# A change to a kernel

A Trainium2 kernel in raw Bass for eight cores. Each change is traced through the code before it is run; then its result is given, and at the end why.

## The inputs

From the reference program:

~~~python
kernel_name = 'mk_conv_preact_d4_conv_nhwc256_r4_4f69e1'
~~~

The reference program's inputs, by name, type and shape, before any split over the cores:

~~~text
x: float32 [2, 64, 64, 64]
L0_conv_kernel: float32 [3, 3, 2, 32, 64]
L0_conv_bias: float32 [64]
L1_conv_W: float32 [64, 64]
L2_conv_W: float32 [64, 64]
L3_conv_W_in: float32 [256, 64]
L3_conv_conv_w: float32 [128, 1, 4]
L3_conv_conv_b: float32 [128]
L3_conv_W_out: float32 [64, 128]
~~~

## The kernel

This version passes the check below. Parts that the changes do not touch are left out, as marked.

~~~python
from contextlib import ExitStack
import concourse.bass as bass
from concourse import mybir
F32 = mybir.dt.float32
F16 = mybir.dt.float16
U32 = mybir.dt.uint32
ALU = mybir.AluOpType
ACT = mybir.ActivationFunctionType
CORES = 8
B, IMG, C = 2, 64, 64
SHARES = CORES // B
T = IMG * IMG
HALVES = 2
HC = HALVES * C
HT = T // HALVES
HROWS = IMG // HALVES
QT = T // SHARES
SEAMS = SHARES
CTX = C // 2
LAYERS = 2
BANK = 512
CHUNKS = HT // BANK
TILES = T // 128
HTILES = HT // 128
DI = 128
TAPS = 4
GN_EPS = 1e-5
SIM_EPS = 1e-12
XN_SCALE = 256.0
P_SCALE = 2.0 ** 14
RELU_SCALE = P_SCALE ** 0.5 / XN_SCALE ** 2
T_SCALE = 16.0
EXPONENT = 0x7F800000
STEP_TILES = 4
GROUPS = T // BANK
PCOLS = STEP_TILES * BANK
COLUMNS = 2
QUAD = 32
QUADS = 128 // QUAD
def blocks_in_order():
    order = []
    for g in range(0, GROUPS, COLUMNS):
        own = range(g, g + COLUMNS)
        inner = [(a, q) for a in own for q in own if q <= a]
        if g:
            inner.sort(key=lambda block: block[0] == block[1])
            order += inner + [(a, q) for a in range(g + COLUMNS, GROUPS) for q in own]
        else:
            order += [(a, q) for q in own for a in range(q, CHUNKS)]
            order += [(a, q) for a in range(CHUNKS, GROUPS) for q in own]
    return order
BLOCKS = blocks_in_order()
STEPS = len(BLOCKS)
QUARTERED = [step for step, (a, g) in enumerate(BLOCKS) if a == g and COLUMNS <= g < GROUPS - COLUMNS]
TURNED = [step for step, (a, g) in enumerate(BLOCKS) if a != g or step in QUARTERED]
HALF_BANK = BANK // 2
HALF_TILES = STEP_TILES // 2
QUARTER = HALF_TILES * HALF_BANK
QUARTERED_COLS = PCOLS - QUARTER
AHEAD, MORE_AHEAD = 2, 3
TURN_LAG = 2
R_SLOTS, P_SLOTS, Q_SLOTS, TURN_SLOTS = 3, 4, 3, 4
PAIRS = (0, 2)
Y_BANKS, Z_BANKS = (4, 5), (6, 7)
PARTIALS = [(g, a) for g in range(0, GROUPS, COLUMNS) for a in range(g + COLUMNS, GROUPS)]
def is_turned(step):
    return step in TURNED
def columns_of(step, tile):
    return HALF_BANK if step in QUARTERED and tile < HALF_TILES else BANK
def tiles_of(weights, step, e):
    if step not in QUARTERED:
        return weights[:, e * 2 * BANK:(e + 1) * 2 * BANK].rearrange("p (z c n) -> p z c n", z=HALF_TILES, c=2)
    if e == 0:
        return weights[:, 0:QUARTER].rearrange("p (z c n) -> p z c n", z=HALF_TILES, c=1)
    return weights[:, QUARTER:QUARTERED_COLS].rearrange("p (c z n) -> p z c n", z=HALF_TILES, c=2)
def made_cols(step):
    return slice(0, QUARTERED_COLS if step in QUARTERED else PCOLS)
def turned_before(step):
    return sum(k < step for k in TURNED)
def similar_until(step):
    return min(step + AHEAD + (step >= MORE_AHEAD), STEPS - 1) + 1
def squared_by_dve(step):
    return step == 0
def steps_done(kind, layer, step, others=False):
    return sum((kind(i) != others) * (layer + (i <= step)) for i in range(STEPS))
def partial_of(step):
    a, g = BLOCKS[step]
    first = g - g % COLUMNS
    return PARTIALS.index((first, a)) if a >= first + COLUMNS else None
def sum_order():
    order = []
    for step in range(STEPS + TURN_LAG):
        if is_turned(step - TURN_LAG):
            a, g = BLOCKS[step - TURN_LAG]
            n = partial_of(step - TURN_LAG)
            order.append(("turned", step - TURN_LAG, ("y", a) if n is None else ("z", n)))
        if step < STEPS:
            order.append(("direct", step, ("y", BLOCKS[step][1])))
    return order
SUMS = sum_order()
FIRST_SUM = {to: (kind, step) for kind, step, to in reversed(SUMS)}
LAST_SUM = {to: (kind, step) for kind, step, to in SUMS}
EMPTIED = [[] for _ in range(STEPS)]
for kind, step, to in SUMS:
    if LAST_SUM[to] == (kind, step):
        EMPTIED[min(step + (TURN_LAG if kind == "turned" else 0) + 1, STEPS - 1)].append(to)
def group_of(to):
    return PARTIALS[to[1]][1] if to[0] == "z" else to[1]
LAST_TO = ("y", GROUPS - 1)
LAST_BANKS = (Y_BANKS[(GROUPS - 1) % len(Y_BANKS)], PAIRS[0])
LAST_ADDED = {group_of(to): to for added in EMPTIED for to in added}
FIRST_KEYS = {a: step for step, (a, g) in reversed(list(enumerate(BLOCKS)))}
FIRST_QUERIES = {g: step for step, (a, g) in reversed(list(enumerate(BLOCKS)))}
NORMED = (3, 2, 0, 1)
VALUES_ORDER = (3, 2, 0, 1)
SQUARED_BY_ACT = (slice(0, BANK), slice(BANK, 2 * BANK), slice(2 * BANK, 2 * BANK + BANK // 2))
SQUARED_BY_DVE = (slice(3 * BANK, HT), slice(2 * BANK + BANK // 2, 3 * BANK))
LOW_AHEAD_OF_POOL = 2
SPREAD_PLACES = ((4, 0), (0, 0), (4, 1), (4, 2))
SPREAD_TOGETHER = (2, 3)
def spread_place(i, tile):
    first, at = SPREAD_PLACES[i]
    return first + tile, slice(at * 128, (at + 1) * 128)
VBATCH = 4
VALUE_BATCHES = HTILES // VBATCH
ROWS = BANK // IMG
LEAD = TAPS
STRIP_ROWS = HROWS + 2
TAP_ROWS = {0: 0, 2: CTX, 1: 2 * CTX}
CENTRE_ROW = 3 * CTX
NORM_PACK = 4
LAST_ROW = (HTILES // NORM_PACK - 1) * HALVES
CONST_WIDTHS = (128, HC, 128, LAST_ROW + 32, SEAMS)
START_WARM = 13
STRIPS_SHARED = 2
PLACED_WIDTHS = (3 * C, LAYERS * HC, 1)
WARM_PRODUCTS = ((0, 8), (10, 3), (6, 8), (10, 12))
OWN = 4
PIECE = QT // OWN
def half_of(h):
    return slice(h * C, (h + 1) * C)
def chunk(n):
    return slice(n * BANK, (n + 1) * BANK)
SHARED_COLS = [chunk(n) for n in range(CHUNKS - 1)] + [
    slice(HT - BANK, HT - BANK // 2), slice(HT - BANK // 2, HT)]
WITHIN_HALVES = (slice(0, BANK // 2), slice(BANK // 2, BANK))
SPARE_BANK = 5
def conv_bank(n, within):
    return SPARE_BANK if n == CHUNKS - 1 and within.start >= BANK // 2 else n
def own_piece(n):
    return slice(n * PIECE, (n + 1) * PIECE)
def strip_part(n):
    return 0 if n == 0 else n * ROWS + 2, (n + 1) * ROWS + 2
STRIP_INNER = slice(1, IMG - 1)
STRIP_EDGES = (
# ... lines 156 to 159 left out
class Chain:
    def __init__(self, eng, sem):
        self.eng, self.sem, self.n = eng, sem, 0
    def link(self, ins):
        self.n += 1
        ins.then_inc(self.sem, 1)
        self.eng.wait_ge(self.sem, self.n)
def build(nc, x, x_strips, constants, placed_weights, w_in, dw_w, dw_b, w_out, out):
    with ExitStack() as ctx:
        def sb(name, shape, dt=F32):
            return ctx.enter_context(nc.sbuf_tensor(name, shape, dt))
        def sem(name):
            return ctx.enter_context(nc.semaphore(name))
        X = sb("X", [HC, HT])
        Xn = sb("Xn", [HC, HT])
        Hn, Hsq = sb("Hn", [HC, HT]), sb("Hsq", [HC, HT])
        XS = sb("XS", [128, T], F16)
        XR = sb("XR", [128, T], F16)
        consts = sb("consts", [128, sum(CONST_WIDTHS)])
        starts = [sum(CONST_WIDTHS[:i]) for i in range(len(CONST_WIDTHS))]
        ident, quad_mean, strip_mean, tile_rows, mask = (
            consts[:, a:a + n] for a, n in zip(starts, CONST_WIDTHS))
# ... lines 182 to 184 left out
        w_diag = placed[:, 3 * C:3 * C + LAYERS * HC].rearrange("p (l n) -> p l n", n=HC)
        conv_bias = placed[:, 3 * C + LAYERS * HC:]
        conv_seam = sb("conv_seam", [128, 2, SEAMS, C])
        w_sq = sb("w_sq", [HC, LAYERS, HC])
        w_pow = sb("w_pow", [HC, LAYERS, HC])
        w_scaled = sb("w_scaled", [HC, LAYERS, HC])
        y_unscale = sb("y_unscale", [HC, LAYERS])
# ... lines 192 to 210 left out
        dev2 = sb("dev2", [HC, 1])
        eps, unread = sb("eps", [HC, 1]), sb("unread", [HC, 1])
        gvar = sb("gvar", [HC, 1])
        gstd = sb("gstd", [HC, 1])
        rstd0 = sb("rstd0", [HC, 1])
        newton = sb("newton", [HC, 1])
        rhalf = sb("rhalf", [HC, 1])
# ... lines 218 to 221 left out
        n2, nrm, nrt, inv = (sb(n, [128, 128]) for n in ("n2", "nrm", "nrt", "inv"))
        TW = sb("TW", [128, HALVES, HTILES, C])
# ... lines 224 to 232 left out
        before = sb("before", [HC, TAPS - 1])
# ... lines 234 to 236 left out
        Yg = [Hsq[:, own_piece(n)] for n in range(OWN)]
        PS = ctx.enter_context(nc.psum_tensor("PS", [128, 8, BANK], F32))
        def value_sums(v):
            return PS[:, v, :].rearrange("p (k h d) -> p h k d", h=HALVES, d=C)
        consts_loaded, placed_loaded, ssm_w_loaded = (
            sem(n) for n in ("consts_loaded", "placed_loaded", "ssm_w_loaded"))
        x_loaded = [sem(f"x_loaded{n}") for n in range(CHUNKS)]
# ... lines 244 to 246 left out
        dve_step = sem("dve_step")
        wsq_ready, wnorm_ready, wstd_in, wstd_ready, wscaled_ready = (
            sem(n) for n in ("wsq_ready", "wnorm_ready", "wstd_in", "wstd_ready", "wscaled_ready"))
        wgate_ready, gate_lo_ready = sem("wgate_ready"), sem("gate_lo_ready")
        wtaps_ready, wtapsT_ready, w_last_ready = sem("wtaps_ready"), sem("wtapsT_ready"), sem("w_last_ready")
        stats_ready, gmean_ready, dev2_ready, gvar_ready, std_ready, norm_ready = (
            sem(n) for n in ("stats_ready", "gmean_ready", "dev2_ready", "gvar_ready", "std_ready", "norm_ready"))
        strip_dve_ready, strip_act_ready, conv_ready, x_updated = (
            sem(n) for n in ("strip_dve_ready", "strip_act_ready", "conv_ready", "x_updated"))
        h_ready, hsq_ready, hsq_dve_ready, n2_ready, n2max_ready, nrm_ready, inv_ready = (
            sem(n) for n in ("h_ready", "hsq_ready", "hsq_dve_ready", "n2_ready", "n2max_ready", "nrm_ready", "inv_ready"))
        bc_ready, xn_ready = sem("bc_ready"), sem("xn_ready")
        hi_ready = [sem(f"hi{h}_ready") for h in range(HALVES)]
        lo_ready = [sem(f"lo{h}_ready") for h in range(HALVES)]
        first_hi_crossed, first_lo_crossed = sem("first_hi_crossed"), sem("first_lo_crossed")
        keys_moved = [sem(f"keys{i}_moved") for i in range(CHUNKS)]
        queries_moved = [None] + [sem(f"queries{i}_moved") for i in range(1, GROUPS)]
        t_ready, tw_ready = sem("t_ready"), sem("tw_ready")
# ... lines 265 to 269 left out
        def wait_squared(eng, layer, step):
            if squared_by_dve(step):
                eng.wait_ge(whole_ready, steps_done(squared_by_dve, layer, step))
            else:
                eng.wait_ge(sq_done, steps_done(squared_by_dve, layer, step, others=True))
        def nth_turned(layer, step):
            return layer * len(TURNED) + turned_before(step)
        def wait_turned(eng, n):
            eng.wait_ge(turned[n % TURN_SLOTS], 16 * QUADS * (n // TURN_SLOTS + 1))
        def wait_weights_used(eng, layer, step):
            if is_turned(step):
                eng.wait_ge(quads_turned, nth_turned(layer, step) + 1)
            eng.wait_ge(pv_done, layer * STEPS + step + 1)
        def wait_summed(eng, layer, to):
            kind, step = LAST_SUM[to]
            if kind == "turned":
                eng.wait_ge(turned_used, nth_turned(layer, step) + 1)
            else:
                eng.wait_ge(pv_done, layer * STEPS + step + 1)
# ... lines 289 to 295 left out
        def _(sp):
# ... lines 297 to 308 left out
            for layer in range(LAYERS):
# ... lines 310 to 314 left out
                for i in range(CHUNKS):
                    cols = chunk(CHUNKS + i)
                    sp.wait_ge(hi_ready[1], layer * CHUNKS + i + 1)
                    sp.dma_start(XS[0:C, cols], XR[C:HC, cols]).then_inc(keys_moved[i], 16)
                    sp.wait_ge(lo_ready[1], layer * CHUNKS + i + 1)
                    sp.dma_start(XR[0:C, cols], XS[C:HC, cols]).then_inc(queries_moved[CHUNKS + i], 16)
                for step in TURNED:
                    n = nth_turned(layer, step)
# ... lines 323 to 336 left out
        def _(pool):
# ... lines 338 to 347 left out
            for side, ky in enumerate((0, 2)):
                for k in range(SEAMS):
                    nc.gpsimd.tensor_tensor(conv_seam[:, side, k, :], conv_w[:, ky, :],
                                            mask[:, k:k + 1].to_broadcast([128, C]), ALU.mult).then_inc(seam_w_ready, 1)
            nc.gpsimd.tensor_tensor(w_sq[:], w_diag, w_diag, ALU.mult).then_inc(wsq_ready, 1)
            rows = half_of(1)
            for layer in range(LAYERS):
                pool.wait_ge(lo_ready[0], layer * CHUNKS + LOW_AHEAD_OF_POOL)
                for i in range(CHUNKS):
                    cols, at = chunk(i), chunk(CHUNKS + i)
                    pool.wait_ge(xn_ready, layer * CHUNKS + i + 1)
                    one = ones[rows, 0:1].to_broadcast([C, BANK])
                    nc.gpsimd.tensor_tensor(XR[rows, at], Xn[rows, cols], one, ALU.mult).then_inc(hi_ready[1], 1)
                    pool.wait_ge(hi_ready[1], layer * CHUNKS + i + 1)
                    nc.gpsimd.tensor_tensor(XS[rows, at], Xn[rows, cols], XR[rows, at], ALU.subtract).then_inc(
                        lo_ready[1], 1)
            other = half_of(1)
# ... lines 365 to 373 left out
        def _(act):
            def group_std(done):
                act.wait_ge(gmean_ready, done)
                nc.scalar.activation(dev2[:], PS[:, 6, 0:1], ACT.Square, bias=mv[:, 0:1], scale=-1.0).then_inc(dev2_ready, 1)
                act.wait_ge(gvar_ready, done)
                nc.scalar.activation(gstd[:], PS[:, 4, 0:1], ACT.Sqrt, bias=eps[:]).then_inc(std_ready, 1)
            act.wait_ge(eps_ready, 1)
            nc.scalar.activation(unread[:], eps[:], ACT.Sqrt)
            group_std(1)
            act.wait_ge(norm_ready, 1)
            for n in range(CHUNKS):
# ... lines 385 to 388 left out
                    ins = nc.scalar.activation(part, part, ACT.Identity, bias=nshift[:], scale=rstd[:])
                ins.then_inc(strip_act_ready, 1)
            act.wait_ge(wstd_in, 1)
            nc.scalar.activation(w_pow[:], w_pow[:], ACT.Sqrt).then_inc(wstd_ready, 1)
            for layer in range(LAYERS):
                if layer == 1:
                    act.wait_ge(wtapsT_ready, 1)
# ... lines 396 to 402 left out
                for cols in SQUARED_BY_ACT:
                    nc.scalar.activation(Hsq[:, cols], X[:, cols], ACT.Square, bias=nshift[:],
                                         scale=rstd[:]).then_inc(hsq_ready, 1)
                for n, v in enumerate(VALUES_ORDER):
                    if n == 1:
                        act.wait_ge(n2max_ready, layer + 1)
                        nc.scalar.activation(nrm[:], n2[:], ACT.Sqrt).then_inc(nrm_ready, 1)
                    act.wait_ge(t_ready, layer * VALUE_BATCHES + n + 1)
                    nc.scalar.activation(TW[:, :, v * VBATCH:(v + 1) * VBATCH, :], value_sums(v), ACT.Copy).then_inc(
                        tw_ready, 1)
                def high_part(i):
                    act.wait_ge(xn_ready, layer * CHUNKS + i + 1)
                    cols = chunk(i)
                    nc.scalar.activation(XS[0:C, cols], Xn[0:C, cols], ACT.Copy).then_inc(hi_ready[0], 1)
                    if i == 0:
                        nc.scalar.activation(XR[C:HC, cols], Xn[0:C, cols], ACT.Copy).then_inc(first_hi_crossed, 1)
                def relu(step, parts=range(2)):
                    at = layer * STEPS + step
                    if at >= R_SLOTS:
                        wait_squared(act, *divmod(at - R_SLOTS, STEPS))
                    for e in parts:
                        bank = PAIRS[(at * 2 + e) % len(PAIRS)]
                        act.wait_ge(s_ready, at * 2 + e + 1)
                        cols = columns_of(step, e * HALF_TILES)
                        nc.scalar.activation(tiles_of(Rr[at % R_SLOTS], step, e),
                                             PS[:, bank:bank + 2, 0:cols].rearrange("p z (c n) -> p z c n", n=HALF_BANK),
                                             ACT.Relu, scale=RELU_SCALE).then_inc(relu_done, 1)
                def square(step):
                    at = layer * STEPS + step
                    act.wait_ge(relu_done, at * 2 + 2)
                    if at >= P_SLOTS:
                        wait_weights_used(act, *divmod(at - P_SLOTS, STEPS))
                    cols = made_cols(step)
                    nc.scalar.activation(Pp[at % P_SLOTS][:, cols], Rr[at % R_SLOTS][:, cols], ACT.Square).then_inc(sq_done, 1)
                for i in range(CHUNKS - 1):
                    high_part(i)
                relu(0, [0])
                high_part(CHUNKS - 1)
                relu(0, [1])
                for step in range(STEPS):
                    if step + 1 < STEPS:
# ... lines 444 to 450 left out
            for n in range(OWN):
                nc.scalar.activation(seq[C:2 * C, LEAD + n * PIECE:LEAD + (n + 1) * PIECE], X[own, own_piece(n)],
                                     ACT.Identity, bias=nshift[own, :], scale=rstd[own, :]).then_inc(seq_second_ready, 1)
            for n in range(OWN):
                act.wait_ge(uz_ready, n + 1)
# ... lines 456 to 459 left out
        def _(dve):
            link = Chain(dve, dve_step).link
            nc.vector.memset(eps[:], GN_EPS).then_inc(eps_ready, 1)
            for n in range(CHUNKS):
                dve.wait_ge(x_loaded[n], 16)
                ins = nc.vector.bn_stats(bn[:, n, :], X[:, chunk(n)])
            link(ins)
            def group_norm(done, mean_column=0, entries=len(SHARED_COLS)):
                nc.vector.bn_aggr(mv[:], bn[:, 0:entries, :].rearrange("p n s -> p (n s)")).then_inc(stats_ready, 1)
                dve.wait_ge(dev2_ready, done)
                nc.vector.tensor_copy(gmean[:], PS[:, 6, mean_column:mean_column + 1])
                dve.wait_ge(std_ready, done)
                nc.vector.reciprocal(rstd0[:], gstd[:])
                link(nc.vector.tensor_scalar(gvar[:], PS[:, 4, 0:1], GN_EPS, None, ALU.add))
                nc.vector.scalar_tensor_tensor(out=newton[:], in0=rstd0[:], scalar=rstd0[:, 0:1], in1=gvar[:],
                                               op0=ALU.mult, op1=ALU.mult)
                nc.vector.tensor_scalar(rhalf[:], rstd0[:], -0.5, None, ALU.mult)
# ... lines 477 to 480 left out
                nc.vector.scalar_tensor_tensor(out=nshift[:], in0=newton[:], scalar=-3.0, in1=mhalf[:],
                                               op0=ALU.add, op1=ALU.mult).then_inc(norm_ready, 1)
            def normalised(out_, in_, rows):
                return nc.vector.tensor_scalar(out_, in_, gmean[rows, 0:1], rstd[rows, 0:1], ALU.subtract, ALU.mult)
            def normalise_strips(n):
                dve.wait_ge(strip_loaded[n], 16)
                first, end = strip_part(n)
                if n < STRIPS_SHARED:
                    part = strip[0][:, first:end, STRIP_INNER]
                    normalised(part, part, slice(0, HC))
                for rows, edge in STRIP_EDGES:
                    part = strips[rows, :, first:end, edge]
                    ins = normalised(part, part, rows)
                ins.then_inc(strip_dve_ready, 1)
            def add_conv(n, cols):
                within = slice(cols.start - n * BANK, cols.stop - n * BANK)
                nc.vector.scalar_tensor_tensor(out=X[:, cols], in0=PS[:, conv_bank(n, within), within],
                                               scalar=conv_bias, in1=X[:, cols], op0=ALU.add,
                                               op1=ALU.add).then_inc(x_updated, 1)
            def scale_value_weights():
                flat = "p l n -> p (l n)"
                dve.wait_ge(wnorm_ready, 1)
                nc.vector.tensor_scalar(w_pow[:].rearrange(flat), PS[:, 4, 0:LAYERS * HC], 1e-30, None,
                                        ALU.max).then_inc(wstd_in, 1)
                dve.wait_ge(wstd_ready, 1)
                bits = w_pow[:].rearrange(flat).bitcast(U32)
                link(nc.vector.tensor_scalar(bits, bits, EXPONENT, None, ALU.bitwise_and))
                mirrored = w_sq[:].rearrange(flat).bitcast(U32)
                link(nc.vector.tensor_scalar(mirrored, bits, EXPONENT, None, ALU.bitwise_xor))
                nc.vector.scalar_tensor_tensor(out=w_scaled[:], in0=w_diag, scalar=T_SCALE / 2, in1=w_sq[:],
                                               op0=ALU.mult, op1=ALU.mult).then_inc(wscaled_ready, 1)
            def output_scales():
                dve.wait_ge(wscaled_ready, 1)
                for l in range(LAYERS):
                    ins = nc.vector.scalar_tensor_tensor(out=w_sq[:, l, :], in0=w_pow[:, l, :],
                                                         scalar=1.0 / (T_SCALE * P_SCALE), in1=ident,
                                                         op0=ALU.mult, op1=ALU.mult)
                link(ins)
                link(nc.vector.tensor_reduce(out=y_unscale[:], in_=w_sq[:], axis=mybir.AxisListType.X, op=ALU.add))
            def last_weights():
                dve.wait_ge(ssm_w_loaded, 16 * 4)
                for i in range(TAPS):
                    ins = nc.vector.tensor_scalar(w_taps_nat[:, i, :], w_in_nat[:, 0, :], dw[:, TAPS - 1 - i:TAPS - i], None,
                                                  ALU.mult)
                ins.then_inc(wtaps_ready, 1)
                gate = w_in_nat[:, 1, :]
                link(nc.vector.scalar_tensor_tensor(out=gate_abs[:], in0=gate, scalar=-1.0, in1=gate, op0=ALU.mult,
                                                    op1=ALU.max))
                link(nc.vector.tensor_reduce(out=gate_max[:], in_=gate_abs[:], axis=mybir.AxisListType.X, op=ALU.max))
                link(nc.vector.tensor_scalar(gate_pow[:], gate_max[:], 1e-30, None, ALU.max))
                bits = gate_pow[:].bitcast(U32)
                link(nc.vector.tensor_scalar(bits, bits, EXPONENT, None, ALU.bitwise_and))
                link(nc.vector.reciprocal(gate_inv[:], gate_pow[:]))
                nc.vector.tensor_scalar(gate_unscale[:], gate_pow[:], 1.0 / (T_SCALE * XN_SCALE), None, ALU.mult)
                nc.vector.tensor_scalar(gate_nat[:], gate, gate_inv[:, 0:1], T_SCALE, ALU.mult, ALU.mult).then_inc(
                    wgate_ready, 1)
            def split_gate():
                dve.wait_ge(w_last_ready, 1)
                for half in (half_of(0), half_of(1)):
                    nc.vector.tensor_tensor(gate_lo[half, :], gate_t[:], gate_hi[0:C, :], ALU.subtract).then_inc(
                        gate_lo_ready, 1)
# ... lines 542 to 555 left out
            for layer in range(LAYERS):
                group_norm(layer + 2)
                dve.wait_ge(norm_ready, layer + 2)
                for n, i in enumerate(NORMED):
                    if n == CHUNKS - 1:
                        dve.wait_ge(n2_ready, layer + 1)
                        nc.vector.tensor_scalar(n2[:], PS[:, 7, 0:128], SIM_EPS, None, ALU.max).then_inc(n2max_ready, 1)
                    normalised(Hn[:, chunk(i)], X[:, chunk(i)], slice(0, HC)).then_inc(h_ready, 1)
                    if n < len(SQUARED_BY_DVE):
                        cols = SQUARED_BY_DVE[n]
                        dve.wait_ge(h_ready, layer * len(NORMED) + n + 1)
                        nc.vector.tensor_tensor(Hsq[:, cols], Hn[:, cols], Hn[:, cols], ALU.mult).then_inc(hsq_dve_ready, 1)
                dve.wait_ge(nrm_ready, layer + 1)
                link(nc.vector.reciprocal(nrm[:], nrm[:]))
                link(nc.vector.scalar_tensor_tensor(out=nrt[:], in0=nrm[:], scalar=-0.5 * XN_SCALE, in1=nrm[:],
                                                    op0=ALU.mult, op1=ALU.mult))
                link(nc.vector.tensor_tensor(nrt[:], nrt[:], n2[:], ALU.mult))
                nc.vector.scalar_tensor_tensor(out=inv[:], in0=nrt[:], scalar=1.5 * XN_SCALE, in1=nrm[:],
                                               op0=ALU.add, op1=ALU.mult).then_inc(inv_ready, 1)
                def unit_vectors(i):
                    dve.wait_ge(bc_ready, layer * CHUNKS + i + 1)
                    (bank, cols), (last, _) = spread_place(i, 0), spread_place(i, STEP_TILES - 1)
                    Xn_i, Hn_i = (of[:, chunk(i)].rearrange("p (k n) -> p k n", n=128) for of in (Xn, Hn))
                    nc.vector.tensor_tensor(Xn_i, PS[:, bank:last + 1, cols], Hn_i, ALU.mult).then_inc(xn_ready, 1)
                def low_part(i):
                    rows, cols = half_of(0), chunk(i)
                    dve.wait_ge(hi_ready[0], layer * CHUNKS + i + 1)
                    nc.vector.tensor_tensor(XS[C:HC, cols], Xn[rows, cols], XS[rows, cols], ALU.subtract).then_inc(
                        lo_ready[0], 1)
                    if i == 0:
                        dve.wait_ge(lo_ready[0], layer * CHUNKS + 1)
                        nc.vector.tensor_copy(XR[rows, cols], XS[C:HC, cols]).then_inc(first_lo_crossed, 1)
                unit_vectors(0)
                unit_vectors(1)
                for i in range(CHUNKS):
                    low_part(i)
                    if i + 2 < CHUNKS:
                        unit_vectors(i + 2)
                def turn_quads(step):
                    at, n = layer * STEPS + step, nth_turned(layer, step)
                    wait_squared(dve, layer, step)
                    if n >= Q_SLOTS:
                        wait_turned(dve, n - Q_SLOTS)
                    tiles, first = (HALF_TILES, QUARTER) if step in QUARTERED else (STEP_TILES, 0)
                    squares = tiles * tiles * 128
                    nc.vector.transpose(
                        Pq[n % Q_SLOTS][:, 0:squares].rearrange("p (b j k r) -> p k j b r", b=QUADS, j=tiles, k=tiles),
                        Pp[at % P_SLOTS][:, first:first + squares].rearrange("p (k j r b) -> p k j b r", k=tiles, j=tiles,
                                                                             b=QUADS)
                    ).then_inc(quads_turned, 1)
                def whole_square(step):
                    at = layer * STEPS + step
                    dve.wait_ge(relu_done, at * 2 + 2)
                    if at >= P_SLOTS:
                        wait_weights_used(dve, *divmod(at - P_SLOTS, STEPS))
                    cols = made_cols(step)
                    relu = Rr[at % R_SLOTS][:, cols]
                    nc.vector.tensor_tensor(Pp[at % P_SLOTS][:, cols], relu, relu, ALU.mult).then_inc(whole_ready, 1)
                def add_to_image(group, bank, freed, part, within=slice(0, BANK)):
                    nonlocal added
                    first = group % CHUNKS * BANK
# ... lines 617 to 626 left out
                def add_sums(group):
                    wait_summed(dve, layer, ("y", group))
                    for part in range(2):
                        add_to_image(group, Y_BANKS[group % len(Y_BANKS)], y_used, part)
                def add_partial(n):
                    wait_summed(dve, layer, ("z", n))
                    for part in range(2):
                        add_to_image(PARTIALS[n][1], Z_BANKS[n % len(Z_BANKS)], z_used, part)
                def statistics(n):
                    return nc.vector.bn_stats(bn[:, n, :], X[:, SHARED_COLS[n]])
                def add_last_halves():
                    for n, within in enumerate(WITHIN_HALVES):
                        if n == 0:
                            dve.wait_ge(last_half_summed, layer + 1)
                        else:
                            dve.wait_ge(turned_used, (layer + 1) * len(TURNED))
                        for part in range(2):
                            add_to_image(GROUPS - 1, LAST_BANKS[n], y_used if n else None, part, within)
                        dve.wait_ge(x_added, added)
                        ins = statistics(CHUNKS - 1 + n)
                    return ins
# ... lines 648 to 684 left out
            def into_image(n):
                dve.wait_ge(o_ready, n + 1)
                nc.vector.tensor_tensor(X[own, own_piece(n)], PS[0:C, 4 + n, 0:PIECE], X[own, own_piece(n)],
                                        ALU.add).then_inc(x_final, 1)
# ... lines 689 to 696 left out
        def _(pe):
            mm = nc.tensor.matmul
            def keep_warm(products):
                for _ in range(products):
                    mm(PS[:, 7, 0:128], ones[:], ones[:], start=True, stop=True)
            def group_means(done, means=quad_mean):
                keep_warm(WARM_PRODUCTS[done - 1][0])
                pe.wait_ge(stats_ready, done)
                ins = mm(PS[:, 6, 0:1], quad_mean, mv[:, 0:1], start=True, stop=True)
                if means is not quad_mean:
                    ins = mm(PS[:, 6, 1:2], means, mv[:, 0:1], start=True, stop=True)
                ins.then_inc(gmean_ready, 1)
                mm(PS[:, 4, 0:1], means, mv[:, 1:2], start=True, stop=False)
                pe.wait_ge(dev2_ready, done)
                mm(PS[:, 4, 0:1], means, dev2[:], start=False, stop=True).then_inc(gvar_ready, 1)
                keep_warm(WARM_PRODUCTS[done - 1][1])
            pe.wait_ge(ones_ready, 1)
# ... lines 714 to 717 left out
            for n in range(CHUNKS):
# ... lines 719 to 724 left out
                def operand(h, ky, cols):
                    first = n * ROWS + ky + cols.start // IMG
                    return strip[h][:, first:first + (cols.stop - cols.start) // IMG, :].rearrange("p r w -> p (r w)")
                def taps(h, ky, cols, weights, start=False, stop=False):
                    return mm(PS[half_of(h), conv_bank(n, cols), cols], weights, operand(h, ky, cols), start=start, stop=stop)
                for cols in [slice(0, BANK)] if n < CHUNKS - 1 else WITHIN_HALVES:
# ... lines 731 to 744 left out
                if n == 0:
                    pe.wait_ge(wsq_ready, 1)
                    mm(PS[:, 4, 0:LAYERS * HC], ones[:], w_sq[:].rearrange("p l n -> p (l n)"), start=True,
                       stop=True).then_inc(wnorm_ready, 1)
            def transpose_last_weights():
                pe.wait_ge(wtaps_ready, 1)
                for s in range(2):
                    nc.tensor.transpose(PS[:, 3, s * DI:(s + 1) * DI],
                                        w_taps_nat[:, 2 * s:2 * s + 2, :].rearrange("d t c -> d (t c)"), ident)
                pe.wait_ge(wgate_ready, 1)
                nc.tensor.transpose(PS[0:C, 3, 2 * DI:3 * DI], gate_nat[:], ident)
                nc.tensor.transpose(PS[:, 3, 3 * DI:3 * DI + C], w_out_nat[:], ident[0:C, 0:C]).then_inc(
                    wtapsT_ready, 1)
            for layer in range(LAYERS):
# ... lines 759 to 761 left out
                def values(v):
                    for i in range(VBATCH):
                        k = v * VBATCH + i
                        ins = mm(PS[:, v, i * HC:(i + 1) * HC],
                                 Hn[:, k * 128:(k + 1) * 128], w_scaled[:, layer, :], start=True, stop=True)
                    ins.then_inc(t_ready, 1)
                def spread(i):
                    for k in range(STEP_TILES):
                        bank, cols = spread_place(i, k)
                        rows = slice(k * 32, (k + 1) * 32)
                        ins = mm(PS[:, bank, cols], row_of[rows, i * STEP_TILES + k, :], inv[rows, :], start=True, stop=True)
                    return ins
# ... lines 774 to 777 left out
                def wait_normed(v):
                    pe.wait_ge(h_ready, layer * len(NORMED) + NORMED.index(v) + 1)
                def squared_norms(cols, start=False, stop=False):
                    for k in range(cols.start // 128, cols.stop // 128):
                        at = LAST_ROW - k // NORM_PACK * HALVES
                        rows = slice(k % NORM_PACK * 32, (k % NORM_PACK + 1) * 32)
                        ins = mm(PS[rows, 7, 0:128], tile_rows[:, at:at + 32], Hsq[:, k * 128:(k + 1) * 128],
                                 start=start, stop=stop)
                    return ins
# ... lines 787 to 791 left out
                for n in range(2):
                    pe.wait_ge(hsq_ready, layer * len(SQUARED_BY_ACT) + n + 1)
                    squared_norms(SQUARED_BY_ACT[n], start=(n == 0))
                pe.wait_ge(hsq_dve_ready, layer * len(SQUARED_BY_DVE) + 1)
                squared_norms(SQUARED_BY_DVE[0])
                pe.wait_ge(hsq_ready, (layer + 1) * len(SQUARED_BY_ACT))
                squared_norms(SQUARED_BY_ACT[2], stop=True)
                pe.wait_ge(hsq_dve_ready, (layer + 1) * len(SQUARED_BY_DVE))
                squared_norms(SQUARED_BY_DVE[1], stop=True).then_inc(n2_ready, 1)
                for v in other_values:
                    wait_normed(v)
                    values(v)
                pe.wait_ge(inv_ready, layer + 1)
                spread(0).then_inc(bc_ready, 1)
                pe.wait_ge(tw_ready, (layer + 1) * VALUE_BATCHES)
                spread(1).then_inc(bc_ready, 1)
                pe.wait_ge(xn_ready, layer * CHUNKS + 1)
                for i in SPREAD_TOGETHER:
                    ins = spread(i)
                ins.then_inc(bc_ready, len(SPREAD_TOGETHER))
                def similarities(step):
                    a, g = BLOCKS[step]
                    at = layer * STEPS + step
                    if step == FIRST_KEYS[a]:
                        half, i = divmod(a, CHUNKS)
                        pe.wait_ge(lo_ready[half], layer * CHUNKS + i + 1)
                        if half == 1:
                            pe.wait_ge(keys_moved[i], (layer + 1) * 16)
                    if step == FIRST_QUERIES[g]:
                        if g == 0:
                            pe.wait_ge(first_hi_crossed, layer + 1)
                            pe.wait_ge(first_lo_crossed, layer + 1)
                        else:
                            pe.wait_ge(queries_moved[g], (layer + 1) * (32 if g < CHUNKS else 16))
                    for jj in range(STEP_TILES):
                        pair = at * 2 + jj // 2
                        bank = PAIRS[pair % len(PAIRS)] + jj % 2
                        if jj % 2 == 0 and step * 2 + jj // 2 >= len(PAIRS):
                            pe.wait_ge(relu_done, pair - len(PAIRS) + 1)
                        j = a * STEP_TILES + jj
                        keys, cols = XS[:, j * 128:(j + 1) * 128], columns_of(step, jj)
                        queries = slice(g * BANK, g * BANK + cols)
                        mm(PS[:, bank, 0:cols], keys, XS[:, queries], start=True, stop=False)
                        ins = mm(PS[:, bank, 0:cols], keys, XR[:, queries], start=False, stop=True)
                        if jj % 2 == 1:
                            ins.then_inc(s_ready, 1)
                def values_of(group, tile):
                    return divmod(group * STEP_TILES + tile, HTILES)
                def wait_bank(kind, step, to):
                    if FIRST_SUM[to] != (kind, step):
                        return
                    if to[0] == "z":
                        n = layer * len(PARTIALS) + to[1]
                        if n >= len(Z_BANKS):
                            pe.wait_ge(z_used, n - len(Z_BANKS) + 1)
                    else:
                        n = layer * GROUPS + to[1]
                        if n >= len(Y_BANKS):
                            pe.wait_ge(y_used, n - len(Y_BANKS) + 1)
                def weighted_sums(step):
                    a, g = BLOCKS[step]
# ... lines 853 to 918 left out
            def out_product(n):
                pe.wait_ge(gated_ready, n + 1)
                mm(PS[0:C, 4 + n, 0:PIECE], w_outT[:], Yg[n], start=True, stop=True).then_inc(o_ready, 1)
# ... lines 922 to 935 left out
_WEIGHTS = ['L3_conv_W_in', 'L3_conv_conv_w', 'L3_conv_conv_b', 'L3_conv_W_out']
def kernel(**inputs):
# ... lines 938 to 961 left out
    bias = _np.concatenate([conv_b] * HALVES)[:, None]
    placed = _np.concatenate([taps.reshape(128, -1), diagonal.reshape(HC, -1), bias], axis=1).astype(x.dtype)
    cores = []
    for core in range(CORES):
# ... lines 966 to 982 left out
    args = [nc.dram_tensor(name, a.shape, _mybir.dt.from_np(a.dtype), kind="ExternalInput").ap()
            for name, a in cores[0].items()]
    args.append(nc.dram_tensor("out_0_dram", (C, QT), _mybir.dt.float32, kind="ExternalOutput").ap())
# ... lines 986 to 990 left out
~~~

## The check

Each version is built for the chip and then run in the instruction-level simulator with its race detector on. The run must end, and the outputs must be finite and agree with the reference within bounds. A version can fail by a data race, a semaphore race, a deadlock, NaN or inf, wrong values, a read of memory that it has not written, or a refusal by the build. The simulator fills memory that was never written with NaN and refuses most reads of bytes that still belong to an earlier tile.

## Change 1, to the kernel above

~~~diff
--- before.py
+++ after.py
@@ -116,11 +116,10 @@
 SQUARED_BY_ACT = (slice(0, BANK), slice(BANK, 2 * BANK), slice(2 * BANK, 2 * BANK + BANK // 2))
 SQUARED_BY_DVE = (slice(3 * BANK, HT), slice(2 * BANK + BANK // 2, 3 * BANK))
 LOW_AHEAD_OF_POOL = 2
-SPREAD_PLACES = ((4, 0), (0, 0), (4, 1), (4, 2))
-SPREAD_TOGETHER = (2, 3)
+SPREAD_BANK = 4
+VALUES_BEHIND_SPREAD = 1
 def spread_place(i, tile):
-    first, at = SPREAD_PLACES[i]
-    return first + tile, slice(at * 128, (at + 1) * 128)
+    return SPREAD_BANK + tile, slice(i * 128, (i + 1) * 128)
 VBATCH = 4
 VALUE_BATCHES = HTILES // VBATCH
 ROWS = BANK // IMG
@@ -211,7 +210,6 @@
         dev2 = sb("dev2", [HC, 1])
         eps, unread = sb("eps", [HC, 1]), sb("unread", [HC, 1])
         gvar = sb("gvar", [HC, 1])
-        gstd = sb("gstd", [HC, 1])
         rstd0 = sb("rstd0", [HC, 1])
         newton = sb("newton", [HC, 1])
         rhalf = sb("rhalf", [HC, 1])
@@ -237,7 +235,7 @@
         Yg = [Hsq[:, own_piece(n)] for n in range(OWN)]
         PS = ctx.enter_context(nc.psum_tensor("PS", [128, 8, BANK], F32))
         def value_sums(v):
-            return PS[:, v, :].rearrange("p (k h d) -> p h k d", h=HALVES, d=C)
+            return PS[:, VALUES_ORDER.index(v), :].rearrange("p (k h d) -> p h k d", h=HALVES, d=C)
         consts_loaded, placed_loaded, ssm_w_loaded = (
             sem(n) for n in ("consts_loaded", "placed_loaded", "ssm_w_loaded"))
         x_loaded = [sem(f"x_loaded{n}") for n in range(CHUNKS)]
@@ -376,9 +374,9 @@
                 act.wait_ge(gmean_ready, done)
                 nc.scalar.activation(dev2[:], PS[:, 6, 0:1], ACT.Square, bias=mv[:, 0:1], scale=-1.0).then_inc(dev2_ready, 1)
                 act.wait_ge(gvar_ready, done)
-                nc.scalar.activation(gstd[:], PS[:, 4, 0:1], ACT.Sqrt, bias=eps[:]).then_inc(std_ready, 1)
+                nc.scalar.activation(rstd0[:], PS[:, 4, 0:1], ACT.Abs_reciprocal_sqrt, bias=eps[:]).then_inc(std_ready, 1)
             act.wait_ge(eps_ready, 1)
-            nc.scalar.activation(unread[:], eps[:], ACT.Sqrt)
+            nc.scalar.activation(unread[:], eps[:], ACT.Abs_reciprocal_sqrt)
             group_std(1)
             act.wait_ge(norm_ready, 1)
             for n in range(CHUNKS):
@@ -389,7 +387,7 @@
                     ins = nc.scalar.activation(part, part, ACT.Identity, bias=nshift[:], scale=rstd[:])
                 ins.then_inc(strip_act_ready, 1)
             act.wait_ge(wstd_in, 1)
-            nc.scalar.activation(w_pow[:], w_pow[:], ACT.Sqrt).then_inc(wstd_ready, 1)
+            nc.scalar.activation(w_pow[:], w_pow[:], ACT.Abs_reciprocal_sqrt).then_inc(wstd_ready, 1)
             for layer in range(LAYERS):
                 if layer == 1:
                     act.wait_ge(wtapsT_ready, 1)
@@ -403,13 +401,16 @@
                 for cols in SQUARED_BY_ACT:
                     nc.scalar.activation(Hsq[:, cols], X[:, cols], ACT.Square, bias=nshift[:],
                                          scale=rstd[:]).then_inc(hsq_ready, 1)
-                for n, v in enumerate(VALUES_ORDER):
+                def copy_values(n):
+                    v = VALUES_ORDER[n]
                     if n == 1:
                         act.wait_ge(n2max_ready, layer + 1)
-                        nc.scalar.activation(nrm[:], n2[:], ACT.Sqrt).then_inc(nrm_ready, 1)
+                        nc.scalar.activation(nrm[:], n2[:], ACT.Abs_reciprocal_sqrt).then_inc(nrm_ready, 1)
                     act.wait_ge(t_ready, layer * VALUE_BATCHES + n + 1)
                     nc.scalar.activation(TW[:, :, v * VBATCH:(v + 1) * VBATCH, :], value_sums(v), ACT.Copy).then_inc(
                         tw_ready, 1)
+                for n in range(VALUE_BATCHES - VALUES_BEHIND_SPREAD):
+                    copy_values(n)
                 def high_part(i):
                     act.wait_ge(xn_ready, layer * CHUNKS + i + 1)
                     cols = chunk(i)
@@ -434,10 +435,13 @@
                         wait_weights_used(act, *divmod(at - P_SLOTS, STEPS))
                     cols = made_cols(step)
                     nc.scalar.activation(Pp[at % P_SLOTS][:, cols], Rr[at % R_SLOTS][:, cols], ACT.Square).then_inc(sq_done, 1)
-                for i in range(CHUNKS - 1):
-                    high_part(i)
+                high_part(0)
+                for n in range(VALUE_BATCHES - VALUES_BEHIND_SPREAD, VALUE_BATCHES):
+                    copy_values(n)
+                high_part(1)
                 relu(0, [0])
-                high_part(CHUNKS - 1)
+                high_part(2)
+                high_part(3)
                 relu(0, [1])
                 for step in range(STEPS):
                     if step + 1 < STEPS:
@@ -469,7 +473,6 @@
                 dve.wait_ge(dev2_ready, done)
                 nc.vector.tensor_copy(gmean[:], PS[:, 6, mean_column:mean_column + 1])
                 dve.wait_ge(std_ready, done)
-                nc.vector.reciprocal(rstd0[:], gstd[:])
                 link(nc.vector.tensor_scalar(gvar[:], PS[:, 4, 0:1], GN_EPS, None, ALU.add))
                 nc.vector.scalar_tensor_tensor(out=newton[:], in0=rstd0[:], scalar=rstd0[:, 0:1], in1=gvar[:],
                                                op0=ALU.mult, op1=ALU.mult)
@@ -507,16 +510,16 @@
                 link(nc.vector.tensor_scalar(bits, bits, EXPONENT, None, ALU.bitwise_and))
                 mirrored = w_sq[:].rearrange(flat).bitcast(U32)
                 link(nc.vector.tensor_scalar(mirrored, bits, EXPONENT, None, ALU.bitwise_xor))
-                nc.vector.scalar_tensor_tensor(out=w_scaled[:], in0=w_diag, scalar=T_SCALE / 2, in1=w_sq[:],
+                nc.vector.scalar_tensor_tensor(out=w_scaled[:], in0=w_diag, scalar=T_SCALE * 2, in1=w_pow[:],
                                                op0=ALU.mult, op1=ALU.mult).then_inc(wscaled_ready, 1)
             def output_scales():
                 dve.wait_ge(wscaled_ready, 1)
                 for l in range(LAYERS):
-                    ins = nc.vector.scalar_tensor_tensor(out=w_sq[:, l, :], in0=w_pow[:, l, :],
-                                                         scalar=1.0 / (T_SCALE * P_SCALE), in1=ident,
+                    ins = nc.vector.scalar_tensor_tensor(out=w_pow[:, l, :], in0=w_sq[:, l, :],
+                                                         scalar=1.0 / (4 * T_SCALE * P_SCALE), in1=ident,
                                                          op0=ALU.mult, op1=ALU.mult)
                 link(ins)
-                link(nc.vector.tensor_reduce(out=y_unscale[:], in_=w_sq[:], axis=mybir.AxisListType.X, op=ALU.add))
+                link(nc.vector.tensor_reduce(out=y_unscale[:], in_=w_pow[:], axis=mybir.AxisListType.X, op=ALU.add))
             def last_weights():
                 dve.wait_ge(ssm_w_loaded, 16 * 4)
                 for i in range(TAPS):
@@ -566,7 +569,6 @@
                         dve.wait_ge(h_ready, layer * len(NORMED) + n + 1)
                         nc.vector.tensor_tensor(Hsq[:, cols], Hn[:, cols], Hn[:, cols], ALU.mult).then_inc(hsq_dve_ready, 1)
                 dve.wait_ge(nrm_ready, layer + 1)
-                link(nc.vector.reciprocal(nrm[:], nrm[:]))
                 link(nc.vector.scalar_tensor_tensor(out=nrt[:], in0=nrm[:], scalar=-0.5 * XN_SCALE, in1=nrm[:],
                                                     op0=ALU.mult, op1=ALU.mult))
                 link(nc.vector.tensor_tensor(nrt[:], nrt[:], n2[:], ALU.mult))
@@ -585,12 +587,9 @@
                     if i == 0:
                         dve.wait_ge(lo_ready[0], layer * CHUNKS + 1)
                         nc.vector.tensor_copy(XR[rows, cols], XS[C:HC, cols]).then_inc(first_lo_crossed, 1)
-                unit_vectors(0)
-                unit_vectors(1)
                 for i in range(CHUNKS):
+                    unit_vectors(i)
                     low_part(i)
-                    if i + 2 < CHUNKS:
-                        unit_vectors(i + 2)
                 def turn_quads(step):
                     at, n = layer * STEPS + step, nth_turned(layer, step)
                     wait_squared(dve, layer, step)
@@ -762,7 +761,7 @@
                 def values(v):
                     for i in range(VBATCH):
                         k = v * VBATCH + i
-                        ins = mm(PS[:, v, i * HC:(i + 1) * HC],
+                        ins = mm(PS[:, VALUES_ORDER.index(v), i * HC:(i + 1) * HC],
                                  Hn[:, k * 128:(k + 1) * 128], w_scaled[:, layer, :], start=True, stop=True)
                     ins.then_inc(t_ready, 1)
                 def spread(i):
@@ -798,17 +797,18 @@
                 squared_norms(SQUARED_BY_ACT[2], stop=True)
                 pe.wait_ge(hsq_dve_ready, (layer + 1) * len(SQUARED_BY_DVE))
                 squared_norms(SQUARED_BY_DVE[1], stop=True).then_inc(n2_ready, 1)
-                for v in other_values:
+                for v in other_values[:-VALUES_BEHIND_SPREAD]:
                     wait_normed(v)
                     values(v)
                 pe.wait_ge(inv_ready, layer + 1)
                 spread(0).then_inc(bc_ready, 1)
-                pe.wait_ge(tw_ready, (layer + 1) * VALUE_BATCHES)
-                spread(1).then_inc(bc_ready, 1)
+                for v in other_values[-VALUES_BEHIND_SPREAD:]:
+                    wait_normed(v)
+                    values(v)
                 pe.wait_ge(xn_ready, layer * CHUNKS + 1)
-                for i in SPREAD_TOGETHER:
+                for i in range(1, CHUNKS):
                     ins = spread(i)
-                ins.then_inc(bc_ready, len(SPREAD_TOGETHER))
+                ins.then_inc(bc_ready, CHUNKS - 1)
                 def similarities(step):
                     a, g = BLOCKS[step]
                     at = layer * STEPS + step
@@ -817,21 +817,25 @@
                         pe.wait_ge(lo_ready[half], layer * CHUNKS + i + 1)
                         if half == 1:
                             pe.wait_ge(keys_moved[i], (layer + 1) * 16)
-                    if step == FIRST_QUERIES[g]:
-                        if g == 0:
-                            pe.wait_ge(first_hi_crossed, layer + 1)
-                            pe.wait_ge(first_lo_crossed, layer + 1)
-                        else:
-                            pe.wait_ge(queries_moved[g], (layer + 1) * (32 if g < CHUNKS else 16))
+                    if step == FIRST_QUERIES[g] and g:
+                        pe.wait_ge(queries_moved[g], (layer + 1) * (32 if g < CHUNKS else 16))
                     for jj in range(STEP_TILES):
                         pair = at * 2 + jj // 2
                         bank = PAIRS[pair % len(PAIRS)] + jj % 2
                         if jj % 2 == 0 and step * 2 + jj // 2 >= len(PAIRS):
                             pe.wait_ge(relu_done, pair - len(PAIRS) + 1)
+                        if step == 0 and jj % 2 == 0:
+                            pe.wait_ge(tw_ready, layer * VALUE_BATCHES + PAIRS[pair % len(PAIRS)] + 2)
                         j = a * STEP_TILES + jj
                         keys, cols = XS[:, j * 128:(j + 1) * 128], columns_of(step, jj)
                         queries = slice(g * BANK, g * BANK + cols)
                         mm(PS[:, bank, 0:cols], keys, XS[:, queries], start=True, stop=False)
+                        if step == 0 and jj == 0:
+                            continue
+                        if step == 0 and jj == 1:
+                            pe.wait_ge(first_hi_crossed, layer + 1)
+                            pe.wait_ge(first_lo_crossed, layer + 1)
+                            mm(PS[:, bank - 1, 0:cols], XS[:, (j - 1) * 128:j * 128], XR[:, queries], start=False, stop=True)
                         ins = mm(PS[:, bank, 0:cols], keys, XR[:, queries], start=False, stop=True)
                         if jj % 2 == 1:
                             ins.then_inc(s_ready, 1)
~~~

### Trace

1. The hunks in order.
 - `SPREAD_PLACES` goes. `spread_place(i, tile)` gives bank `4 + tile`, columns `i*128:(i+1)*128`.
 - `gstd` goes. `value_sums(v)` reads bank `VALUES_ORDER.index(v)`.
 - ACT uses `Abs_reciprocal_sqrt` into `rstd0`, `unread`, `w_pow` and `nrm`. DVE loses two reciprocals.
 - ACT's value copies split: n = 0..2, then `high_part(0)`, n = 3, `high_part(1)`, half of relu 0, `high_part(2)`, `high_part(3)`, the rest.
 - `w_scaled` takes `w_pow`. `output_scales` reads `w_sq` and writes `w_pow`.
 - DVE interleaves `unit_vectors(i)` and `low_part(i)`.
 - PE: `values(v)` changes bank, the last one comes after `spread(0)`, and `spread(1..3)` share one increment of 3. Similarities of step 0 gain `tw_ready` waits and delay the XR product of tile 0.

2. Value banks. `VALUES_ORDER = (3, 2, 0, 1)` gives v=3 bank 0, v=2 bank 1, v=0 bank 2, v=1 bank 3. Writer and reader both use `VALUES_ORDER.index(v)`, and four products of 128 columns fill 512, so they agree. The definition of `other_values` is left out. The use here needs a sliceable sequence in the order (2, 0, 1), which matches `t_ready` counting.

3. Does the first value write bank 0 too early? In layer 0 bank 0 held convolution sums, read by `add_conv` on DVE. A value product follows `wait_normed`, and `h_ready` comes from a DVE instruction that follows those reads in DVE's strict FIFO. In layer 1 bank 0 held the last half-sums (`LAST_BANKS` = (5, 0)). `add_last_halves` waits `x_added` and takes statistics before `h_ready`. Closed in both layers.

4. Bank 3 holds transposed last weights in layer 1, which ACT copies in partly omitted lines before the squares. `values(1)` is issued after PE has waited `hsq_ready` for all three ACT squares, which stand behind those copies on ACT. The bank is free.

5. Spread 0 writes banks 4..7, columns 0:128, after `inv_ready`. Bank 7 held the norms, which DVE read into `n2` before computing `inv`. `spread(1)` to `spread(3)` write the same four banks at columns 128:512. Could they collide with DVE reading spread 0? PE has `pe.wait_ge(xn_ready, layer*CHUNKS + 1)`, and that increment is attached to the reading multiply. DVE reads the next one only at `bc_ready >= layer*4+2`, and the count goes 1 to 4 with the last product. No simultaneous access arises. Each row tile k always targets bank 4+k, so different row tiles never share a bank. `start=True` clears bits and not data, as the Trainium skill's PSUM page states, so spread columns written earlier stay readable.

6. Do weighted sums reach bank 4 (`Y_BANKS`) while DVE still reads spread 3? `weighted_sums` is partly left out. Its step 0 weights come from `whole_square(0)` on DVE, queued after all `unit_vectors`, and consuming them needs `whole_ready`. The old spreads 2 and 3 were in banks 4..7 as well. The printed producers order it.

7. Similarities of step 0, layer 0: at = 0.
 - jj=0: pair 0, bank 0, waits `tw_ready >= 0+0+2`: copies n=0,1 done, banks 0 and 1 free.
 - jj=1: bank 1.
 - jj=2: pair 1, `PAIRS[1]=2`, waits `tw_ready >= 4`: banks 2 and 3 free.
 In layer 1, at*2 is even, so the waits are 6 and 8. All of `TW` is then complete before any weighted sum.

8. The delayed product. jj=0 issues `start=True, stop=False` in bank 0 and continues. jj=1 starts bank 1, waits both crossings, adds `XS[:, 0:128]` by XR to bank 0, then tile 1 to bank 1, then increments `s_ready`. Two open groups stand in different banks, so neither `first_mm` clears the other's bits. `cols` is 512 for both since step 0 is not quartered, and a = 0 gives j-1 = 0. Is XR read unwritten? Rows C:HC come from `first_hi_crossed`, rows 0:C from `first_lo_crossed`; tiles 2 and 3 follow in PE order. Is XS ready for jj=0? `lo_ready[0] >= layer*4+1` comes from DVE after it waited `hi_ready[0]`, so both row halves of chunk 0 exist.

9. Deadlock walk.
 - ACT copies n=0..2: PE issues values 2 and 0 after `n2_ready`, before `inv_ready`. `nrm` needs `n2max_ready`, which needs only PE's norms.
 - PE spread 0, DVE unit 0, DVE low 0 waits `hi_ready[0]` from `high_part(0)`, which waits xn 1.
 - ACT copy n=3 needs `values(1)`, issued after spread 0 with no wait on ACT beyond h.
 - PE spreads 1..3 after xn 1; DVE unit 1; ACT `high_part(1)` gets xn 2.
 - `relu(0,[0])` needs `s_ready` 1, needing both crossings, `lo_ready` 1, `tw_ready` 2.
 - `high_part(2)` needs xn 3: DVE `low_part(1)` waits hi 2, already issued. Chunk 3 likewise.
 Pool waits `lo_ready[0]` at 2, reached by `low_part(1)`. No cycle appears.

10. Arithmetic of the value scale. XOR of the exponent turns 2^k into 2^(1-k). With p the truncated reciprocal root, `w_sq = 2/p`. `w_scaled = w*2*T*p`, and the unscale is `(2/p)/(4*T*P) = 1/(2*p*T*P)`. The product is w/P, as before. 2p lies between 1/norm and 2/norm, the old range. A coarse activation changes both sides alike, since both come from the same bits.

11. Hazards on these buffers. `w_sq` is written by a linked XOR. `w_scaled` reads `w_pow`, and `output_scales` waits `wscaled_ready` before overwriting it. The reduce now reads `w_pow` after `link(ins)`. All closed.

12. Norm. `rstd0` is the approximate reciprocal root of variance plus eps. `newton = rstd0^2*gvar`, `(newton-3)*rhalf` refines it, and the final form `(newton-3)*mhalf` gives `nshift` (middle lines omitted). `nrm` is refined by `(-0.5*256*nrm^2*n2 + 384)*nrm`. The Trainium skill's ScalarE page warns of accuracy issues in `Rsqrt`; one Newton step squares the error, so an approximation of modest quality suffices. The removed reciprocals' links are not needed: `std_ready` and `nrm_ready` waits cover the new reads. ACT's next `rstd0` write follows a new `stats_ready`, which DVE signals after the previous reads in FIFO.

13. `Abs_reciprocal_sqrt` has fp32 PSUM or SBUF input and SBUF output, with the bias operand as in the old `Sqrt`. The skill does not list this name, a small remaining risk. Omitted uses of `gstd` cannot be judged.

14. Forecast: the riskiest new accesses are the early similarities in banks 0 to 3, closed by `pe.wait_ge(tw_ready, layer * VALUE_BATCHES + PAIRS[...] + 2)`, and spreads 1..3 over banks DVE reads, closed by the `xn_ready` wait. Nothing found fails, so a pass is expected.

Verdict before the run: it passes the check (chance of passing: 86 in 100).

### Result

The version passed the check.

## Why change 1 passed

A near version failed with a data race:

~~~text
PsumBankConflict: PSUM bank conflict (core 0): Activation READ(PS) and the earlier DVE READ(PS) both use PSUM bank 4, partitions 0-31, and nothing orders them: the earlier instruction is DVE instruction #8 and engine Activation is only synchronized with DVE instructions through #6.
Prior Instruction I-1317 : DVE TensorScalarPtr wait:S[gvar_ready]>=1 out=[dt.float32@gvar_set:[[1, 128], [1, 1]]] in=[dt.float32@PS_set+2048:[[4096, 128], [1, 1]], 0.00001] op0=AluOpType.add reverse0=False op1=AluOpType.bypass reverse1=False apply_transpose=False is_tensor_scalar_addr=False is_scalar_tensor_tensor=False is_tensor_tensor_scan=False negate_second_output=False  update:S[dve_step]++1
[cut]
~~~

From that version to this one:

~~~diff
--- before.py
+++ after.py
@@ -473,7 +473,6 @@
                 dve.wait_ge(dev2_ready, done)
                 nc.vector.tensor_copy(gmean[:], PS[:, 6, mean_column:mean_column + 1])
-                dve.wait_ge(gvar_ready, done)
+                dve.wait_ge(std_ready, done)
                 link(nc.vector.tensor_scalar(gvar[:], PS[:, 4, 0:1], GN_EPS, None, ALU.add))
-                dve.wait_ge(std_ready, done)
                 nc.vector.scalar_tensor_tensor(out=newton[:], in0=rstd0[:], scalar=rstd0[:, 0:1], in1=gvar[:],
                                                op0=ALU.mult, op1=ALU.mult)
~~~

The easiest place to break was `group_norm`. ACT's `nc.scalar.activation(rstd0[:], PS[:, 4, 0:1], ...)` and DVE's `tensor_scalar(gvar[:], PS[:, 4, 0:1], ...)` both read PSUM bank 4. The gvar read needs no value from ACT, so moving it earlier looks free. The rule is from the PSUM page: two engines must not access one bank and quadrant at once, reads against reads included.

The kept line `dve.wait_ge(std_ready, done)` stands before the DVE read. `std_ready` is incremented by the ACT activation itself, so its read has finished.

The near version waited `gvar_ready` there and put the `std_ready` wait after the gvar read. Both reads were then released by the same PE product. The message names I-1317, the DVE read at `PS_set+2048`, which is bank 4 (4 x 512), waiting `S[gvar_ready]>=1`. The Activation instruction is cut off; it is likely the `group_std` read, which waits only for PE's `gvar_ready`.

The other new accesses are ordered too: `tw_ready` waits of 2 and 4 (layer 0), 6 and 8 (layer 1) before step 0's similarities, and `xn_ready` before spreads 1 to 3 write further columns of banks 4 to 7.

The trace in hindsight. The forecast was right, but the trace never asked about the two reads of bank 4 in `group_std` and `group_norm`. Step 12 cites `std_ready` only as covering the read of `rstd0`; the same wait also separates the bank reads. Steps 5, 7, 8 and 9 close the spread, value and similarity risks soundly.

Step 12 is false in "The removed reciprocals' links": only `reciprocal(nrm[:], nrm[:])` carried a link; `reciprocal(rstd0[:], gstd[:])` had none.

Steps 2 (`other_values`), 4 (position of ACT's copies) and 6 (where `whole_square(0)` is queued) rest on left-out lines. The result settles the doubt of step 13: the build takes `Abs_reciprocal_sqrt`, and the simulated values stay within bounds. Its accuracy on a chip is not run.

To carry over. When an ACT result replaces a DVE computation on a PSUM value that both engines read, check that one engine's read still waits for the other's completion: a shared wait on the PE product leaves two reads of one bank unordered.
